# A change to a kernel

A Trainium2 kernel in raw Bass. Each change is traced through the code before it is run; then its result is given, and at the end why.

## The inputs

From the reference program:

~~~python
kernel_name = 'mk_conv_seq_d2_conv_nchw256_r4_32205c'
_drawn_inputs = setup_inputs
def setup_inputs(seed: int=0):
    np.random.seed(seed)
    _w = jnp.asarray
    def _rec_inputs():
        import jax
        import jax.numpy as jnp
        _gk = jax.random.key(seed)
        x = -0.000125 + 0.9999 * jax.random.normal(jax.random.fold_in(_gk, 1), (8, 64, 32, 32), jnp.float32)
        return x
    x = _rec_inputs()
    def _L0_conv_setup():
        import jax, jax.numpy as jnp
        import numpy as np
        HEADS = 8
        DIM_HEAD = 32
        EPS = 1e-05
        key = jax.random.key(seed)
        ks = jax.random.split(key, 4)
        dim = 64
        hidden = HEADS * DIM_HEAD
        x = jax.random.normal(ks[0], (8, dim, 32, 32), dtype=jnp.float32)
        g = jnp.ones((1, dim, 1, 1), jnp.float32)
        b = jnp.zeros((1, dim, 1, 1), jnp.float32)
        w_qkv = jax.random.normal(ks[1], (3 * hidden, dim), dtype=jnp.float32) * dim ** (-0.5)
        w_out = jax.random.normal(ks[2], (dim, hidden), dtype=jnp.float32) * hidden ** (-0.5)
        b_out = jnp.zeros((dim,), jnp.float32)
        return {'x': x, 'g': g, 'b': b, 'w_qkv': w_qkv, 'w_out': w_out, 'b_out': b_out}
    _L0_conv_all = _L0_conv_setup()
    _L0_conv_in = {k: v for k, v in _L0_conv_all.items() if k in ('g', 'b', 'w_qkv', 'w_out', 'b_out')}
    del _L0_conv_all
    def _L1_conv_setup():
        import jax, jax.numpy as jnp
        import numpy as np
        from jax import lax
        BN_EPS = 1e-05
        key = jax.random.key(seed)
        k1, k2 = jax.random.split(key)
        B, C, H, Wd = (32, 64, 56, 56)
        x = jax.random.normal(k1, (B, C, H, Wd), dtype=jnp.float32)
        W = jax.random.normal(k2, (C, C, 3, 3), dtype=jnp.float32) * 0.05
        gamma = jnp.ones((C,), dtype=jnp.float32)
        beta = jnp.zeros((C,), dtype=jnp.float32)
        return {'x': x, 'W': W, 'gamma': gamma, 'beta': beta}
    _L1_conv_all = _L1_conv_setup()
    _L1_conv_in = {k: v for k, v in _L1_conv_all.items() if k in ('W', 'gamma', 'beta')}
    del _L1_conv_all
    return {'x': x, 'L0_conv_g': _L0_conv_in['g'], 'L0_conv_b': _L0_conv_in['b'], 'L0_conv_w_qkv': _L0_conv_in['w_qkv'], 'L0_conv_w_out': _L0_conv_in['w_out'], 'L0_conv_b_out': _L0_conv_in['b_out'], 'L1_conv_W': _L1_conv_in['W'], 'L1_conv_gamma': _L1_conv_in['gamma'], 'L1_conv_beta': _L1_conv_in['beta']}
def setup_inputs(seed=0):
    import zlib
    import numpy as np
    out = dict(_drawn_inputs(seed))
    spreads = {'L0_conv_g': (1.0, 0.2),
     'L0_conv_b': (0.0, 0.1),
     'L0_conv_b_out': (0.0, 0.1),
     'L1_conv_gamma': (1.0, 0.2),
     'L1_conv_beta': (0.0, 0.1)}
    factors = {}
    for name, (base, spread) in spreads.items():
        noise = np.random.default_rng([zlib.crc32(name.encode()), seed]).standard_normal(out[name].shape)
        drawn = base * np.exp(spread * noise) if base else spread * noise
        out[name] = jnp.asarray(drawn.astype(out[name].dtype))
    for name, factor in factors.items():
        out[name] = (out[name] * factor).astype(out[name].dtype)
    return out
~~~

## The kernel

This version passes the check below. Parts that the changes do not touch are left out, as marked.

~~~python
import concourse.bass as bass
from concourse import mybir
from contextlib import ExitStack
def attention_then_binary_conv(nc, x, ln_g, ln_b, w_qkv, w_out, b_out, conv_w, bn_gamma, bn_beta, out):
    f32, bf16, f16 = mybir.dt.float32, mybir.dt.bfloat16, mybir.dt.float16
    ALU, ACT, AX = mybir.AluOpType, mybir.ActivationFunctionType, mybir.AxisListType
    B, C, H, W = x.shape
    P = 128
    N = H * W
    HID = w_out.shape[1]
    DH = 32
    HEADS = HID // DH
    NT = HID // P
    HPT = P // DH
    PAIRS = B // 2
    BANK = 512
    HALVES = N // BANK
    UNITS = PAIRS * HALVES
    CH = N // P
    CPB = CH // HALVES
    GROUPS = CH // 2
    TAPS = conv_w.shape[2] * conv_w.shape[3]
    ROWS = H // HALVES
    SCALE = float(DH) ** -0.5
    LN_EPS = BN_EPS = 1e-5
    LAST = B - 1
# ... lines 27 to 36 stand in the diff
    two = range(2)
    with ExitStack() as ctx:
        def sb(name, shape, dt=f32):
            return ctx.enter_context(nc.sbuf_tensor(name, shape, dt))
        def sem(name):
            return ctx.enter_context(nc.semaphore(name))
        ident = sb("ident", [P, P])
# ... lines 44 to 46 left out
        fold = sb("fold", [P, 2, C])
        fold_neg = sb("fold_neg", [P, 2, C])
        unfold = sb("unfold", [P, P])
# ... lines 50 to 52 left out
        head_mask = sb("head_mask", [P, HPT])
        t_mask = sb("t_mask", [C, 2, C])
        t_keys = sb("t_keys", [C, 2, C])
        t_all = sb("t_all", [C, 2, C])
        w_in = sb("w_in", [P, 3 * NT, C])
        wo_in = sb("wo_in", [C, HID])
        wc_in = sb("wc_in", [C, 2, C * TAPS])
        vec_rows = sb("vec_rows", [5, 2, C])
        vec = sb("vec", [P, 7])
        G_, B_, BO_, GA_, BE_, X1_, OUT_ = range(7)
        w_t = sb("w_t", [C, 3 * HID])
        wqv = sb("wqv", [P, 2 * NT, P])
        wk_hi = sb("wk_hi", [P, HID], bf16)
        wk_lo = sb("wk_lo", [P, HID], bf16)
        wk_max = sb("wk_max", [P, 2, HID], bf16)
        wo_heads = sb("wo_heads", [P, NT, HPT, C])
        u_all = sb("u_all", [P, HEADS, UZ])
        wc_flat = sb("wc_flat", [P, TAPS, C], bf16)
        wc_t = sb("wc_t", [P, 2, 6, C], bf16)
# ... lines 72 to 78 left out
        S = sb("S", [P, B, N], bf16)
        XT = sb("XT", [P, B, CH, 2, C], bf16)
        mx = sb("mx", [P, 2, NT], bf16)
        E = sb("E", [P, 2, CH, HID])
        e_lo = sb("e_lo", [P, 2, CH, HID], bf16)
        PT = sb("PT", [P, NT, P])
        rz = sb("rz", [P, NT])
        R = sb("R", [P, NT, 2, C])
        MM = sb("MM", [P, B, 2, C], bf16)
        SG = sb("SG", [P, B, H + 2, W + 2], bf16)
        Y = sb("Y", [P, N], f16)
        ST = sb("ST", [P, PAIRS, HALVES, 6])
        MV = sb("MV", [P, 2])
        bn = sb("bn", [P, 5])
        BN_SPREAD, BN_LN, BN_INV, BN_SCALE, BN_SHIFT = (slice(i, i + 1) for i in range(5))
        ps = ctx.enter_context(nc.psum_tensor("ps", [P, 8, BANK], f32))
# ... lines 95 to 107 stand in the diff
        m_ps = ps[:, 7, BANK // 2:BANK // 2 + P]
        f_ps = [banks(0), banks(2)]
        c_ps = [banks(4), banks(6), banks(0), banks(2)]
        fs_ps = ps[:, 4, 0:3]
        x_loaded = [sem(f"x_loaded{n}") for n in range(PAIRS + 1)]
        w_loaded, wo_loaded, wc_loaded = sem("w_loaded"), sem("wo_loaded"), sem("wc_loaded")
        vec_loaded, vec_ready = sem("vec_loaded"), sem("vec_ready")
        ident_zeroed, ident_ready, mats_ready = sem("ident_zeroed"), sem("ident_ready"), sem("mats_ready")
        dve_const, cst_ready, mask_ready = sem("dve_const"), sem("cst_ready"), sem("mask_ready")
        wct_zeroed, sg_zeroed = sem("wct_zeroed"), sem("sg_zeroed")
        wt_done, wt_ready, t_built = sem("wt_done"), sem("wt_ready"), sem("t_built")
        wvo_done, wo_ready, wv_ready = sem("wvo_done"), sem("wo_ready"), sem("wv_ready")
        wk_done, wkh_ready, wkl_ready, wkm_ready = sem("wk_done"), sem("wkh_ready"), sem("wkl_ready"), sem("wkm_ready")
        wqv_done, wqv_ready, u_done, u_ready, uz_ready = (
            sem("wqv_done"), sem("wqv_ready"), sem("u_done"), sem("u_ready"), sem("uz_ready"))
        ct_done, ct_kept, wct_ready = sem("ct_done"), sem("ct_kept"), sem("wct_ready")
        centered, squared, var_done, lnv_ready, rstd_ready = (
            sem("centered"), sem("squared"), sem("var_done"), sem("lnv_ready"), sem("rstd_ready"))
        scaled, hi_ready, lo_ready, xt_done = sem("scaled"), sem("hi_ready"), sem("lo_ready"), sem("xt_done")
        stacked = [sem(f"stacked{q}") for q in range(PAIRS)]
        xt_kept = [sem(f"xt_kept{s}") for s in two]
        xt_zeroed = sem("xt_zeroed")
        k_ready = [sem(f"k_ready{t}") for t in range(NT)]
        max_ready = [sem(f"max_ready{t}") for t in range(NT)]
        row_done, row_ready = sem("row_done"), sem("row_ready")
        kt_ready, exp_ready, elo_ready = sem("kt_ready"), sem("exp_ready"), sem("elo_ready")
# ... lines 134 to 146 left out
        def _(sp):
# ... lines 148 to 170 left out
            for n, (q, part) in enumerate(OUT_PARTS):
                by_pool = n in POOL_PARTS
                sp.wait_ge(o_pool if by_pool else o_dve, sum((m in POOL_PARTS) == by_pool for m in range(n + 1)))
                sp.dma_start(out_d[q, :, part], XN[:, q, part]).then_inc(stored, 16)
            sp.wait_ge(stored, 16 * len(OUT_PARTS))
        @block.gpsimd
        def _(pool):
            nc.gpsimd.memset(ident[:], 0.0).then_inc(ident_zeroed, 1)
            pool.wait_ge(ident_zeroed, 1)
            nc.gpsimd.affine_select(out=ident[:], in_=ident[:], compare_op=ALU.not_equal, fill=1.0, base=0,
# ... lines 181 to 184 left out
            nc.gpsimd.memset(wc_t[:], 0.0).then_inc(wct_zeroed, 1)
            pool.wait_ge(wkh_ready, 1)
            for s in two:
                nc.gpsimd.tensor_copy(wk_max[:, s, :], wk_hi[:]).then_inc(wkm_ready, 1)
            for q in range(PAIRS):
# ... lines 190 to 207 stand in the diff
                nc.gpsimd.tensor_tensor(XN[:, q, part], XN[:, q, part], X[:, q, part], ALU.add).then_inc(o_pool, 1)
        @block.scalar
        def _(act):
            act.dma_start(w_in[:], w_d).then_inc(w_loaded, 16)
            act.dma_start(wo_in[:], w_out).then_inc(wo_loaded, 16)
            act.dma_start(wc_in[:], conv_w.rearrange("o i h w -> o (i h w)").unsqueeze(1)
                          .broadcast_to([C, 2, C * TAPS])).then_inc(wc_loaded, 16)
            nc.scalar.preload_act_table_set("natural_log_exp_and_others")
            def square(n):
                act.wait_ge(centered, n + 1)
                if n >= 2:
                    act.wait_ge(var_done, n - 1)
                nc.scalar.activation(sq[:, n % 2, :], pc[n % PC], ACT.Square).then_inc(squared, 1)
            def inverse_std(n):
                act.wait_ge(var_done, n + 1)
                nc.scalar.activation(lnv[:, n % 2, :], pv[n % 2], ACT.Ln, bias=eps[:, 0:1]).then_inc(lnv_ready, 1)
                act.wait_ge(lnv_ready, n + 1)
                if n >= 2:
                    act.wait_ge(scaled, n - 1)
                nc.scalar.activation(rstd[:, n % 2, :], lnv[:, n % 2, :], ACT.Exp, scale=-0.5).then_inc(rstd_ready, 1)
            def keep_xt(n):
                q, h = n // HALVES, n % HALVES
                act.wait_ge(xt_done, n + 1)
                nc.scalar.copy(XT[:, 2 * q:2 * q + 2, h * CPB:(h + 1) * CPB].rearrange("p b k e c -> p (k e) b c"),
                               xt_ps[n % 2].rearrange("p (k b c) -> p k b c", b=2, c=C)).then_inc(xt_kept[n % 2], 1)
            def row(b):
                act.wait_ge(row_done, b + 1)
                act.wait_ge(wkm_ready, 2)
                nc.scalar.activation(wk_max[0:1, b % 2, :], row_ps, ACT.Copy, scale=-1.0 if b % 2 else 1.0
                                     ).then_inc(row_ready, 1)
# ... lines 238 to 271 stand in the diff
                    act.wait_ge(d_done, b - 1)
                nc.scalar.activation(E[:, b % 2, 2 * g:2 * g + 2, :].rearrange("p k j -> p (k j)"), kt_ps[g % 2],
                                     ACT.Exp).then_inc(exp_ready, 1)
            def keep_pt(b):
                act.wait_ge(d_done, b + 1)
                if b:
                    act.wait_ge(r_done, b)
                nc.scalar.copy(PT[:].rearrange("p t c -> p (t c)"), d_ps).then_inc(pt_ready, 1)
            def scale_r(b):
                act.wait_ge(rz_ready, b + 1)
                if b >= 2:
                    act.wait_ge(m_done, b // 2)
                for t in range(NT):
                    nc.scalar.activation(R[:, t, b % 2, :], r_ps[:, t, 0:C], ACT.Copy, scale=rz[:, t:t + 1]
                                         ).then_inc(r_ready, 1)
            for b in range(B):
# ... lines 288 to 300 stand in the diff
                half = slice(d * C, d * C + C)
                nc.scalar.activation(SG[half, 2 * q + d, 1:H + 1, 1:W + 1],
                                     X[half, q, :].rearrange("p (h w) -> p h w", h=H), ACT.Sign,
                                     bias=vec[half, X1_:X1_ + 1]).then_inc(sg_ready, 1)
            def keep_y(h):
                act.wait_ge(conv_done, h + 1)
                nc.scalar.copy(Y[:, h * BANK:(h + 1) * BANK], c_ps[0][:, h * BANK:(h + 1) * BANK]).then_inc(y_ready, 1)
            act.wait_ge(vec_ready, 2)
            keep_pt(LAST - 1)
            signs(0, 0)
            scale_r(LAST - 1)
            signs(0, 1)
            keep_pt(LAST)
            signs(1, 0)
            scale_r(LAST)
            signs(1, 1)
            for d in two:
# ... lines 318 to 320 left out
            for d in two:
# ... lines 322 to 327 left out
            nc.scalar.activation(bn[:, BN_INV], bn[:, BN_LN], ACT.Exp, scale=-0.5).then_inc(bn_act, 1)
            act.wait_ge(affine_ready, 1)
            for q, part in OUT_PARTS:
                src = Y[:, part] if q == 0 else c_ps[q][:, part]
                nc.scalar.activation(XN[:, q, part], src, ACT.Identity, bias=bn[:, BN_SHIFT], scale=bn[:, BN_SCALE]
                                     ).then_inc(t_ready, 1)
        @block.vector
        def _(dve):
            nc.vector.memset(mean_mat[:], 0.0).then_inc(mats_ready, 1)
            nc.vector.memset(eps[:], LN_EPS).then_inc(dve_const, 1)
            dve.wait_ge(mats_ready, 1)
            for d in two:
                nc.vector.memset(mean_mat[d * C:d * C + C, d * C:d * C + C], 1.0 / C).then_inc(mats_ready, 1)
            dve.wait_ge(ident_ready, 1)
# ... lines 342 to 355 stand in the diff
            dve.wait_ge(cst_ready, 2)
            for row in (0, C):
                nc.vector.memset(cst[row:row + 1, 0:1], 0.0).then_inc(cst_ready, 1)
                nc.vector.memset(cst[row:row + 1, 1:2], -1.0).then_inc(cst_ready, 1)
            nc.vector.memset(cst[C:C + 1, 2:3], 0.0).then_inc(cst_ready, 1)
# ... lines 361 to 363 left out
            for g in range(HPT):
                nc.vector.memset(head_mask[g * DH:(g + 1) * DH, g:g + 1], 1.0).then_inc(mask_ready, 1)
            for d in two:
                nc.vector.tensor_copy(t_mask[:, d, :], ident[0:C, 0:C]).then_inc(mask_ready, 1)
            dve.wait_ge(mask_ready, 1 + HPT + 2)
            nc.vector.memset(t_mask[0:1], -1.0).then_inc(mask_ready, 1)
            dve.wait_ge(mask_ready, 1 + HPT + 3)
            nc.vector.memset(t_mask[0:1, :, 0:1], 0.0).then_inc(mask_ready, 1)
            nc.vector.memset(u_all[:, :, C:UZ], 0.0).then_inc(uz_ready, 1)
# ... lines 373 to 382 stand in the diff
            nc.vector.tensor_scalar(t_all[:], t_mask[:], vec[0:C, G_:G_ + 1], None, ALU.mult).then_inc(t_built, 1)
# ... lines 384 to 398 stand in the diff
                dve.wait_ge(rstd_ready, n + 1)
                nc.vector.tensor_tensor(XN[:, q, part], pc[n % PC], rstd[:, n % 2, :], ALU.mult).then_inc(scaled, 1)
            def split_x(n):
                q, h = n // HALVES, n % HALVES
                part = slice(h * BANK, (h + 1) * BANK)
                dve.wait_ge(scaled, n + 1)
                if n == 0:
                    dve.wait_ge(cst_ready, 8)
                if n >= 4:
                    dve.wait_ge(xt_done, n - 3)
                    dve.wait_ge(stacked[q - 2], 64)
                nc.vector.tensor_scalar(x_hi[:, q % 2, part], XN[:, q, part], gate, const_hi, ALU.mult, ALU.add
                                        ).then_inc(hi_ready, 1)
                dve.wait_ge(hi_ready, n + 1)
                nc.vector.scalar_tensor_tensor(x_lo[:, q % 2, part], XN[:, q, part], gate,
                                               x_hi[:, q % 2, part], op0=ALU.mult, op1=ALU.subtract
                                               ).then_inc(lo_ready, 1)
            def keep_xt(n):
                q, h = n // HALVES, n % HALVES
                dve.wait_ge(xt_done, n + 1)
                nc.vector.tensor_copy(XT[:, 2 * q:2 * q + 2, h * CPB:(h + 1) * CPB]
                                      .rearrange("p b k e c -> p (k e) b c"),
                                      xt_ps[n % 2].rearrange("p (k b c) -> p k b c", b=2, c=C)
                                      ).then_inc(xt_kept[n % 2], 1)
            def row_max(b, t):
                dve.wait_ge(k_ready[t], b + 1)
# ... lines 425 to 445 stand in the diff
                    dve.wait_ge(d_done, b - 1)
                half = slice(h * CPB, (h + 1) * CPB)
                e = E[:, b % 2, half, :].rearrange("p k j -> p (k j)")
                nc.vector.tensor_tensor(e_lo[:, b % 2, half, :].rearrange("p k j -> p (k j)"), e,
                                        e.bitcast(bf16)[:, 1::2], ALU.subtract).then_inc(elo_ready, 1)
            def reciprocal_z(b):
                dve.wait_ge(r_done, b + 1)
                if b:
                    dve.wait_ge(r_ready, b * 2)
                nc.vector.reciprocal(rz[:].unsqueeze(2), r_ps[:, :, C:UZ]).then_inc(rz_ready, 1)
            def split_m(q):
                dve.wait_ge(m_done, q + 1)
                for d in two:
                    m = m_ps[:, d * C:(d + 1) * C]
                    nc.vector.tensor_scalar(MM[:, 2 * q + d, 0, :], m, mask_of[d], None, ALU.mult).then_inc(mm_hi, 1)
                    dve.wait_ge(mm_hi, 2 * q + d + 1)
                    nc.vector.scalar_tensor_tensor(MM[:, 2 * q + d, 1, :], m, mask_of[d], MM[:, 2 * q + d, 0, :],
                                                   op0=ALU.mult, op1=ALU.subtract).then_inc(mm_ready, 1)
            def add_input(q):
                dve.wait_ge(f_done[q % 2], q // 2 + 1)
                nc.vector.scalar_tensor_tensor(X[:, q, :], XN[:, q, :], vec[:, G_:G_ + 1], f_ps[q % 2],
                                               op0=ALU.mult, op1=ALU.add).then_inc(x1_ready, 1)
            def statistics(q, h):
                part = slice(h * BANK, (h + 1) * BANK)
                if q == 0:
                    dve.wait_ge(y_ready, h + 1)
                else:
                    dve.wait_ge(conv_done, HALVES * q + h + 1)
                nc.vector.bn_stats(ST[:, q, h, :], Y[:, part] if q == 0 else c_ps[q][:, part]).then_inc(st_ready, 1)
            for b in range(B):
                if b + 1 < B:
                    row_max(b + 1, 0)
# ... lines 478 to 490 stand in the diff
            add_input(1)
            add_input(2)
            reciprocal_z(LAST)
            split_m(3)
            add_input(3)
# ... lines 496 to 501 left out
            nc.vector.tensor_tensor(bn[:, BN_SCALE], bn[:, BN_INV], vec[:, GA_:GA_ + 1], ALU.mult
                                    ).then_inc(scale_ready, 1)
            dve.wait_ge(scale_ready, 1)
            nc.vector.scalar_tensor_tensor(bn[:, BN_SHIFT], fs_ps[:, 0:1], bn[:, BN_SCALE], vec[:, OUT_:OUT_ + 1],
                                           op0=ALU.mult, op1=ALU.add).then_inc(affine_ready, 1)
            for n, (q, part) in enumerate(OUT_PARTS):
                if n not in POOL_PARTS:
                    dve.wait_ge(t_ready, n + 1)
                    nc.vector.tensor_tensor(XN[:, q, part], XN[:, q, part], X[:, q, part], ALU.add
                                            ).then_inc(o_dve, 1)
        @block.tensor
        def _(pe):
            def center(n):
                q, h = n // HALVES, n % HALVES
                pe.wait_ge(x_loaded[n if q == 0 else q + 1], 16)
                if n >= PC:
                    pe.wait_ge(scaled, n - PC + 1)
                nc.tensor.matmul(pc[n % PC], center_mat[:], X[:, q, h * BANK:(h + 1) * BANK], start=True, stop=True
                                 ).then_inc(centered, 1)
            def variance(n):
                pe.wait_ge(squared, n + 1)
                if n >= 2:
                    pe.wait_ge(lnv_ready, n - 1)
                nc.tensor.matmul(pv[n % 2], mean_mat[:], sq[:, n % 2, :], start=True, stop=True
                                 ).then_inc(var_done, 1)
            def transpose_x(n):
                q, h = n // HALVES, n % HALVES
                pe.wait_ge(lo_ready, n + 1)
                if n >= 2:
                    pe.wait_ge(xt_kept[n % 2], n // 2)
                for k in range(CPB):
                    for e, src in enumerate((x_hi, x_lo)):
                        last = nc.tensor.transpose(xt_ps[n % 2][:, (2 * k + e) * P:(2 * k + e + 1) * P],
                                                   src[:, q % 2, (h * CPB + k) * P:(h * CPB + k + 1) * P],
                                                   ident_bf[:])
                last.then_inc(xt_done, 1)
# ... lines 538 to 544 stand in the diff
                last.then_inc(k_ready[t], 1)
# ... lines 546 to 551 stand in the diff
                last.then_inc(row_done, 1)
            def keys_t(b, g):
                if g == 0:
                    pe.wait_ge(row_ready, b + 1)
                if b * GROUPS + g >= 2:
                    pe.wait_ge(exp_ready, b * GROUPS + g - 1)
                for k in (2 * g, 2 * g + 1):
                    dst = kt_ps[g % 2][:, (k % 2) * HID:(k % 2 + 1) * HID]
                    chunk = S[:, b, k * P:(k + 1) * P]
                    nc.tensor.matmul(dst, chunk, wk_max[:, b % 2, :], start=True, stop=False)
                    last = nc.tensor.matmul(dst, chunk, wk_lo[:], start=False, stop=True)
                last.then_inc(kt_ready, 1)
            def context(b):
                if b:
                    pe.wait_ge(pt_ready, b)
                pe.wait_ge(exp_ready, (b + 1) * GROUPS)
# ... lines 568 to 572 left out
                for h in two:
                    pe.wait_ge(elo_ready, 2 * b + h + 1)
                    for k in range(h * CPB, (h + 1) * CPB):
                        d = k % 2
                        last = nc.tensor.matmul(d_ps[d * C:d * C + C, :], XT[:, b, k, 0, :], e_lo[:, b % 2, k, :],
                                                start=False, stop=(k >= CH - 2))
# ... lines 579 to 585 stand in the diff
                for h in range(HEADS):
                    t, g = h // HPT, h % HPT
                    last = nc.tensor.matmul(r_ps[g * DH:(g + 1) * DH, t, :], PT[:, t, g * DH:(g + 1) * DH],
                                            u_all[:, h, :], start=True, stop=True)
                last.then_inc(r_done, 1)
            def matrix(q):
                pe.wait_ge(r_ready, 4 * q + 4)
                for t in range(NT):
# ... lines 594 to 679 stand in the diff
                for h in range(HALVES):
                    for e in two:
                        for d in two:
                            last = nc.tensor.matmul(f_ps[q % 2][d * C:d * C + C, h * BANK:(h + 1) * BANK],
                                                    MM[:, 2 * q + d, e, :],
                                                    S[:, 2 * q + d, h * BANK:(h + 1) * BANK],
                                                    start=(e == 0), stop=(e == 1))
                last.then_inc(f_done[q % 2], 1)
            def convolve(q, h):
# ... lines 689 to 692 left out
                for k in range(6):
                    r, c = h * ROWS + k // 3, k % 3
                    for d in two:
                        last = nc.tensor.matmul(c_ps[q][d * C:d * C + C, h * BANK:(h + 1) * BANK],
                                                wc_t[:, d, k, :], SG[:, 2 * q + d, r:r + ROWS, c:c + W],
# ... lines 698 to 730 stand in the diff
            project(LAST)
            convolve(0, 0)
            matrix(3)
            convolve(0, 1)
            apply_matrix(3)
            pe.wait_ge(pt_ready, B)
            pe.wait_ge(mm_ready, B)
# ... lines 738 to 740 left out
            fold_mat, fold_neg_mat = fold[:].rearrange("p d c -> p (d c)"), fold_neg[:].rearrange("p d c -> p (d c)")
# ... lines 742 to 746 left out
            nc.tensor.matmul(fs_ps[:, 2:3], unfold[:], MV[:, 0:1], start=True, stop=True).then_inc(fold_done, 1)
# ... lines 748 to 765 left out
~~~

## The check

Each version is built for the chip and then run in the instruction-level simulator with its race detector on. The run must end, and the outputs must be finite and agree with the reference within bounds. A version can fail by a data race, a semaphore race, a deadlock, NaN or inf, wrong values, a read of memory that it has not written, or a refusal by the build. The simulator fills memory that was never written with NaN and refuses most reads of bytes that still belong to an earlier tile.

## Change 1, to the kernel above

~~~diff
--- before.py
+++ after.py
@@ -27,10 +27,10 @@
     UZ = C + 1
     OUT_PARTS = [(n // HALVES, slice(n % HALVES * BANK, (n % HALVES + 1) * BANK)) for n in range(PAIRS * HALVES)]
     POOL_PARTS = (3, 6)
-    XT_BY_ACT = (1, 3, 5)
-    PC = 3
+    XT_BY_ACT = (1, 3, 5, 6, 7)
+    PC = 4
     WARM = 7
-    TAPS_FIRST = 5
+    TAPS_FIRST = 8
     x_d = x.rearrange("(q b) c h w -> q (b c) (h w)", b=2)
     out_d = out.rearrange("(q b) c h w -> q (b c) (h w)", b=2)
     w_d = w_qkv.rearrange("(k p) i -> p k i", p=P)
@@ -95,13 +95,11 @@
         def banks(a, n=2):
             return ps[:, a:a + n, :].rearrange("p a n -> p (a n)")
         pc = [ps[:, n, :] for n in range(PC)]
-        prep = ps[:, 3, :]
         pv = [ps[:, 4, :], ps[:, 5, :]]
         xt_ps = [ps[:, 6, :].bitcast(bf16), ps[:, 7, :].bitcast(bf16)]
-        prep_b = ps[:, 6, :]
-        prep_c = ps[:, 7, :]
-        k_ps = [banks(2), banks(0)]
-        row_ps = ps[0:1, 2, 0:HID]
+        w_ps, o_ps = ps[:, 6, :], ps[:, 7, :]
+        k_ps = [banks(0), banks(2)]
+        row_ps = ps[0:1, 4, 0:HID]
         kt_ps = [ps[:, 4, :], ps[:, 5, :]]
         d_ps = ps[:, 6, 0:HID]
         r_ps = ps[:, 7, 0:NT * UZ].rearrange("p (t c) -> p t c", c=UZ)
@@ -190,18 +188,17 @@
                 for s in two:
                     pool.wait_ge(xt_kept[s], q + 1)
                 nc.gpsimd.memset(XT[:, 2 * q:2 * q + 2, :, 1, 0:1], 0.0).then_inc(xt_zeroed, 1)
-                if q == 2:
-                    pool.wait_ge(ct_kept, 2)
-                    pool.wait_ge(wct_zeroed, 1)
-                    copied = 0
-                    for d in two:
-                        own, ahead = slice(d * C, d * C + C), slice(C - d * C, P - d * C)
-                        for half, place, row in ((own, 0, 0), (ahead, 0, 1), (ahead, 3, 2)):
-                            if copied:
-                                pool.wait_ge(wct_ready, copied)
-                            nc.gpsimd.tensor_copy(wc_t[half, d, place:place + 3, :], wc_flat[half, 3 * row:3 * row + 3]
-                                                  ).then_inc(wct_ready, 1)
-                            copied += 1
+            pool.wait_ge(ct_kept, 2)
+            pool.wait_ge(wct_zeroed, 1)
+            copied = 0
+            for d in two:
+                own, ahead = slice(d * C, d * C + C), slice(C - d * C, P - d * C)
+                for half, place, row in ((own, 0, 0), (ahead, 0, 1), (ahead, 3, 2)):
+                    if copied:
+                        pool.wait_ge(wct_ready, copied)
+                    nc.gpsimd.tensor_copy(wc_t[half, d, place:place + 3, :], wc_flat[half, 3 * row:3 * row + 3]
+                                          ).then_inc(wct_ready, 1)
+                    copied += 1
             for n in POOL_PARTS:
                 q, part = OUT_PARTS[n]
                 pool.wait_ge(t_ready, n + 1)
@@ -238,34 +235,25 @@
             act.wait_ge(dve_const, 1)
             square(0)
             square(1)
-            inverse_std(0)
-            square(2)
-            act.wait_ge(wvo_done, 1)
-            nc.scalar.copy(w_t[:, 2 * HID:3 * HID], prep_b[0:C, 0:HID]).then_inc(wv_ready, 1)
-            inverse_std(1)
-            square(3)
-            for n in range(2, UNITS):
+            for n in range(UNITS):
                 inverse_std(n)
-                if n == 2:
-                    act.wait_ge(wqv_done, 1)
-                    nc.scalar.copy(wqv[:].rearrange("p t s -> p (t s)"), prep).then_inc(wqv_ready, 1)
-                if n == 4:
-                    act.wait_ge(u_done, 1)
-                    nc.scalar.activation(u_all[:, :, 0:C], prep.rearrange("p (h c) -> p h c", c=C), ACT.Copy,
-                                         scale=SCALE).then_inc(u_ready, 1)
-                if n == 5:
-                    act.wait_ge(ct_done, 1)
-                    nc.scalar.activation(wc_flat[:, 0:TAPS_FIRST].rearrange("p t c -> p (t c)"),
-                                         prep[:, 0:TAPS_FIRST * C], ACT.Sign).then_inc(ct_kept, 1)
-                if n == 6:
-                    act.wait_ge(ct_done, 2)
-                    nc.scalar.activation(wc_flat[:, TAPS_FIRST:TAPS].rearrange("p t c -> p (t c)"),
-                                         prep[:, 0:(TAPS - TAPS_FIRST) * C], ACT.Sign).then_inc(ct_kept, 1)
                 if n + 2 < UNITS:
                     square(n + 2)
+                if n == 1:
+                    act.wait_ge(wqv_done, 1)
+                    nc.scalar.copy(wqv[:].rearrange("p t s -> p (t s)"), w_ps).then_inc(wqv_ready, 1)
                 if n - 2 in XT_BY_ACT:
                     keep_xt(n - 2)
             row(0)
+            def out_weights():
+                act.wait_ge(u_done, 1)
+                act.wait_ge(uz_ready, 3)
+                nc.scalar.activation(u_all[:, :, 0:C], o_ps.rearrange("p (h c) -> p h c", c=C), ACT.Copy,
+                                     scale=SCALE).then_inc(u_ready, 1)
+            def tap_signs(part, first, end):
+                act.wait_ge(ct_done, part + 1)
+                nc.scalar.activation(wc_flat[:, first:end].rearrange("p t c -> p (t c)"),
+                                     o_ps[:, 0:(end - first) * C], ACT.Sign).then_inc(ct_kept, 1)
             def exp(b, g):
                 act.wait_ge(kt_ready, b * GROUPS + g + 1)
                 if b >= 2:
@@ -288,13 +276,23 @@
                 if b >= 2:
                     keep_pt(b - 2)
                 exp(b, 0)
+                if b == 0:
+                    keep_xt(UNITS - 2)
                 exp(b, 1)
+                if b == 0:
+                    keep_xt(UNITS - 1)
                 exp(b, 2)
+                if b == 0:
+                    out_weights()
                 if b >= 2:
                     scale_r(b - 2)
                 exp(b, 3)
+                if b == 1:
+                    tap_signs(0, 0, TAPS_FIRST)
                 if b + 1 < B:
                     row(b + 1)
+                if b == 1:
+                    tap_signs(1, TAPS_FIRST, TAPS)
             def signs(q, d):
                 act.wait_ge(sg_zeroed, 2)
                 act.wait_ge(x1_ready, q + 1)
@@ -342,14 +340,6 @@
             dve.wait_ge(mats_ready, 3)
             nc.vector.tensor_tensor(center_mat[:], ident[:], mean_mat[:], ALU.subtract).then_inc(mats_ready, 1)
             nc.vector.tensor_copy(ident_bf[:], ident[:]).then_inc(dve_const, 1)
-            nc.vector.tensor_tensor(unfold[:, 0:C], ident[:, 0:C], ident[:, C:P], ALU.add).then_inc(dve_const, 1)
-            dve.wait_ge(dve_const, 3)
-            for d in two:
-                nc.vector.tensor_scalar(fold[:, d, :], unfold[:, 0:C], 0.5, None, ALU.mult).then_inc(dve_const, 1)
-                nc.vector.tensor_scalar(fold_neg[:, d, :], unfold[:, 0:C], -0.5, None, ALU.mult).then_inc(dve_const, 1)
-            dve.wait_ge(dve_const, 7)
-            nc.vector.tensor_tensor(unfold[:], ident[:], fold[:].rearrange("p d c -> p (d c)"),
-                                    ALU.subtract).then_inc(dve_const, 1)
             nc.vector.memset(cst[:], 1.0).then_inc(cst_ready, 1)
             dve.wait_ge(cst_ready, 1)
             nc.vector.memset(const_hi, 0.0).then_inc(cst_ready, 1)
@@ -373,10 +363,18 @@
             dve.wait_ge(uz_ready, 1)
             for row in (0, C):
                 nc.vector.memset(u_all[row:row + 1, :, C:UZ], -1.0).then_inc(uz_ready, 1)
+            nc.vector.tensor_tensor(unfold[:, 0:C], ident[:, 0:C], ident[:, C:P], ALU.add).then_inc(dve_const, 1)
+            dve.wait_ge(dve_const, 3)
+            for d in two:
+                nc.vector.tensor_scalar(fold[:, d, :], unfold[:, 0:C], 0.5, None, ALU.mult).then_inc(dve_const, 1)
+                nc.vector.tensor_scalar(fold_neg[:, d, :], unfold[:, 0:C], -0.5, None, ALU.mult).then_inc(dve_const, 1)
+            dve.wait_ge(dve_const, 7)
+            nc.vector.tensor_tensor(unfold[:], ident[:], fold[:].rearrange("p d c -> p (d c)"),
+                                    ALU.subtract).then_inc(dve_const, 1)
             dve.wait_ge(wt_done, 1)
-            nc.vector.tensor_copy(w_t[:, 0:2 * HID], prep[0:C, :]).then_inc(wt_ready, 1)
+            nc.vector.tensor_copy(w_t[:, 0:2 * HID], w_ps[0:C, :]).then_inc(wt_ready, 1)
             dve.wait_ge(wvo_done, 1)
-            nc.vector.tensor_copy(vec[:, 0:5], prep_c[:, P:P + 5]).then_inc(vec_ready, 1)
+            nc.vector.tensor_copy(vec[:, 0:5], o_ps[:, HID + P:HID + P + 5]).then_inc(vec_ready, 1)
             dve.wait_ge(vec_ready, 1)
             dve.wait_ge(mask_ready, 1 + HPT + 4)
             nc.vector.tensor_scalar(t_keys[:], t_mask[:], vec[0:C, G_:G_ + 1], None, ALU.mult).then_inc(t_built, 1)
@@ -384,15 +382,17 @@
             dve.wait_ge(t_built, 2)
             nc.vector.tensor_scalar(t_all[:, :, 0:1], vec[0:C, B_:B_ + 1].unsqueeze(1).broadcast_to([C, 2, 1]),
                                     -1.0, None, ALU.mult).then_inc(t_built, 1)
-            nc.vector.tensor_tensor(wo_heads[:], prep_c[:, 0:P].rearrange("p (t c) -> p t c", c=C).unsqueeze(2)
+            nc.vector.tensor_copy(w_t[:, 2 * HID:3 * HID], o_ps[0:C, 0:HID]).then_inc(wv_ready, 1)
+            nc.vector.tensor_tensor(wo_heads[:], o_ps[:, HID:HID + P].rearrange("p (t c) -> p t c", c=C).unsqueeze(2)
                                     .broadcast_to([P, NT, HPT, C]),
                                     head_mask[:].unsqueeze(1).unsqueeze(3).broadcast_to([P, NT, HPT, C]),
                                     ALU.mult).then_inc(wo_ready, 1)
-            nc.vector.tensor_tensor(vec[:, X1_:X1_ + 1], vec[:, B_:B_ + 1], vec[:, BO_:BO_ + 1], ALU.add
-                                    ).then_inc(vec_ready, 1)
-            dve.wait_ge(vec_ready, 2)
-            nc.vector.tensor_tensor(vec[:, OUT_:OUT_ + 1], vec[:, X1_:X1_ + 1], vec[:, BE_:BE_ + 1], ALU.add
-                                    ).then_inc(vec_ready, 1)
+            def vector_sums():
+                nc.vector.tensor_tensor(vec[:, X1_:X1_ + 1], vec[:, B_:B_ + 1], vec[:, BO_:BO_ + 1], ALU.add
+                                        ).then_inc(vec_ready, 1)
+                dve.wait_ge(vec_ready, 2)
+                nc.vector.tensor_tensor(vec[:, OUT_:OUT_ + 1], vec[:, X1_:X1_ + 1], vec[:, BE_:BE_ + 1], ALU.add
+                                        ).then_inc(vec_ready, 1)
             def normalise(n):
                 q, h = n // HALVES, n % HALVES
                 part = slice(h * BANK, (h + 1) * BANK)
@@ -425,21 +425,22 @@
                 if b >= 2:
                     dve.wait_ge(row_done, b - 1)
                 nc.vector.tensor_reduce(mx[:, b % 2, t:t + 1], k_ps[t], AX.X, ALU.max).then_inc(max_ready[t], 1)
-            for n in range(UNITS):
+            for n in range(UNITS - 2):
                 normalise(n)
                 split_x(n)
                 if n == 1:
                     dve.wait_ge(wk_done, 1)
-                    nc.vector.tensor_copy(wk_hi[:], prep_c[:, 0:HID]).then_inc(wkh_ready, 1)
+                    nc.vector.tensor_copy(wk_hi[:], o_ps[:, 0:HID]).then_inc(wkh_ready, 1)
                     dve.wait_ge(wkh_ready, 1)
-                    nc.vector.tensor_tensor(wk_lo[:], prep_c[:, 0:HID], wk_hi[:], ALU.subtract).then_inc(wkl_ready, 1)
+                    nc.vector.tensor_tensor(wk_lo[:], o_ps[:, 0:HID], wk_hi[:], ALU.subtract).then_inc(wkl_ready, 1)
                 if n >= 2 and n - 2 not in XT_BY_ACT:
                     keep_xt(n - 2)
-                if n == UNITS - 2:
-                    row_max(0, 0)
+            normalise(UNITS - 2)
+            keep_xt(UNITS - 4)
+            row_max(0, 0)
+            normalise(UNITS - 1)
             row_max(0, 1)
-            for n in (UNITS - 2, UNITS - 1):
-                keep_xt(n)
+            split_x(UNITS - 2)
             def split_lo(b, h):
                 dve.wait_ge(exp_ready, b * GROUPS + 2 * h + 2)
                 if b >= 2:
@@ -478,13 +479,17 @@
                     row_max(b + 1, 1)
                 if b >= 4 and b % 2 == 0:
                     split_m(b // 2 - 2)
+                if b >= 2:
+                    reciprocal_z(b - 2)
+                if b == 0:
+                    split_x(UNITS - 1)
+                if b == 1:
+                    vector_sums()
                 if b:
                     split_lo(b - 1, 1)
+                if b == LAST:
+                    add_input(0)
                 split_lo(b, 0)
-                if b >= 2:
-                    reciprocal_z(b - 2)
-            dve.wait_ge(vec_ready, 3)
-            add_input(0)
             split_lo(LAST, 1)
             split_m(2)
             reciprocal_z(LAST - 1)
@@ -538,7 +543,8 @@
             def keys(b, t):
                 if b:
                     pe.wait_ge(max_ready[t], b)
-                    pe.wait_ge(row_ready, b)
+                if b % 2 == 0:
+                    pe.wait_ge(stacked[b // 2], 64)
                 for h in two:
                     last = nc.tensor.matmul(k_ps[t][:, h * BANK:(h + 1) * BANK], wk_hi[:, t * P:(t + 1) * P],
                                             S[:, b, h * BANK:(h + 1) * BANK], start=True, stop=True)
@@ -546,6 +552,8 @@
             def max_row(b):
                 for t in range(NT):
                     pe.wait_ge(max_ready[t], b + 1)
+                if b:
+                    pe.wait_ge(exp_ready, b * GROUPS - 1)
                 for t in range(NT):
                     last = nc.tensor.matmul(row_ps[:, t * P:(t + 1) * P], mx[:, b % 2, t:t + 1], ident_bf[:],
                                             start=True, stop=True)
@@ -579,7 +587,9 @@
                 last.then_inc(d_done, 1)
             def project(b):
                 pe.wait_ge(pt_ready, b + 1)
-                if b:
+                if b == 0:
+                    pe.wait_ge(ct_kept, 2)
+                else:
                     pe.wait_ge(r_ready, b * 2)
                 if b >= 2:
                     pe.wait_ge(mm_ready, b // 2 * 2)
@@ -594,86 +604,74 @@
                     last = nc.tensor.matmul(m_ps, wqv[:, t, :], R[:, t].rearrange("p b c -> p (b c)"), start=(t == 0),
                                             stop=(t == NT - 1))
                 last.then_inc(m_done, 1)
+            def make_keys_weights():
+                pe.wait_ge(t_built, 3)
+                pe.wait_ge(wt_ready, 1)
+                pe.wait_ge(wv_ready, 1)
+                pe.wait_ge(wo_ready, 1)
+                nc.tensor.matmul(o_ps[:, 0:HID], t_keys[:].rearrange("c d s -> c (d s)"), w_t[:, 0:HID],
+                                 start=True, stop=True).then_inc(wk_done, 1)
+            def make_query_value_weights():
+                for j in range(2 * NT):
+                    last = nc.tensor.matmul(w_ps[:, j * P:(j + 1) * P], w_t[:, HID + j * P:HID + (j + 1) * P],
+                                            t_all[:].rearrange("c d s -> c (d s)"), start=True, stop=True)
+                last.then_inc(wqv_done, 1)
+            def make_out_weights():
+                pe.wait_ge(xt_kept[1], UNITS // 2)
+                for t in range(NT):
+                    last = nc.tensor.matmul(o_ps[:, t * HPT * C:(t + 1) * HPT * C], wqv[:, NT + t, :],
+                                            wo_heads[:, t].rearrange("p h c -> p (h c)"), start=True, stop=True)
+                last.then_inc(u_done, 1)
+            def transpose_taps(first, end):
+                taps = wc_in[:].rearrange("o d (i t) -> o t (d i)", t=TAPS)
+                for k in range(first, end):
+                    last = nc.tensor.transpose(o_ps[:, (k - first) * C:(k - first + 1) * C], taps[:, k, :],
+                                               ident[0:C, 0:C])
+                last.then_inc(ct_done, 1)
             pe.wait_ge(mats_ready, 3)
             for _ in range(WARM):
                 nc.tensor.matmul(ps[:, 7, 0:P], mean_mat[:], mean_mat[:], start=True, stop=True)
             pe.wait_ge(mats_ready, 4)
             center(0)
-            center(1)
             pe.wait_ge(w_loaded, 16)
             for j in range(2 * NT):
-                last = nc.tensor.transpose(prep[0:C, j * P:(j + 1) * P], w_in[:, (NT + j) % (2 * NT), :], ident[:])
+                last = nc.tensor.transpose(w_ps[0:C, j * P:(j + 1) * P], w_in[:, (NT + j) % (2 * NT), :], ident[:])
             last.then_inc(wt_done, 1)
+            center(1)
+            variance(0)
             for t in range(NT):
-                nc.tensor.transpose(prep_b[0:C, t * P:(t + 1) * P], w_in[:, 2 * NT + t, :], ident[:])
+                nc.tensor.transpose(o_ps[0:C, t * P:(t + 1) * P], w_in[:, 2 * NT + t, :], ident[:])
             pe.wait_ge(wo_loaded, 16)
             for t in range(NT):
-                nc.tensor.transpose(prep_c[:, t * C:(t + 1) * C], wo_in[:, t * P:(t + 1) * P], ident[0:C, 0:C])
-            variance(0)
+                nc.tensor.transpose(o_ps[:, HID + t * C:HID + (t + 1) * C], wo_in[:, t * P:(t + 1) * P],
+                                    ident[0:C, 0:C])
             pe.wait_ge(vec_loaded, 5 * 16)
-            nc.tensor.transpose(prep_c[:, P:P + 5], vec_rows[:].rearrange("v d c -> v (d c)"), ident[0:5, 0:5]
-                                ).then_inc(wvo_done, 1)
+            nc.tensor.transpose(o_ps[:, HID + P:HID + P + 5], vec_rows[:].rearrange("v d c -> v (d c)"),
+                                ident[0:5, 0:5]).then_inc(wvo_done, 1)
             variance(1)
             center(2)
-            def make_keys_weights():
-                pe.wait_ge(t_built, 3)
-                pe.wait_ge(wt_ready, 1)
-                pe.wait_ge(vec_ready, 1)
-                pe.wait_ge(wo_ready, 1)
-                nc.tensor.matmul(prep_c[:, 0:HID], t_keys[:].rearrange("c d s -> c (d s)"), w_t[:, 0:HID],
-                                 start=True, stop=True).then_inc(wk_done, 1)
-            def make_query_value_weights():
-                pe.wait_ge(wv_ready, 1)
-                for j in range(2 * NT):
-                    last = nc.tensor.matmul(prep[:, j * P:(j + 1) * P], w_t[:, HID + j * P:HID + (j + 1) * P],
-                                            t_all[:].rearrange("c d s -> c (d s)"), start=True, stop=True)
-                last.then_inc(wqv_done, 1)
-            def make_out_weights():
-                pe.wait_ge(wqv_ready, 1)
-                for t in range(NT):
-                    last = nc.tensor.matmul(prep[:, t * HPT * C:(t + 1) * HPT * C], wqv[:, NT + t, :],
-                                            wo_heads[:, t].rearrange("p h c -> p (h c)"), start=True, stop=True)
-                last.then_inc(u_done, 1)
-            def transpose_taps(first, end):
-                pe.wait_ge(wc_loaded, 16)
-                taps = wc_in[:].rearrange("o d (i t) -> o t (d i)", t=TAPS)
-                for k in range(first, end):
-                    last = nc.tensor.transpose(prep[:, (k - first) * C:(k - first + 1) * C], taps[:, k, :],
-                                               ident[0:C, 0:C])
-                last.then_inc(ct_done, 1)
             center(3)
             make_keys_weights()
             make_query_value_weights()
             for n in range(2, UNITS):
                 variance(n)
-                if n == 3:
-                    make_out_weights()
-                if n == 4:
-                    pe.wait_ge(u_ready, 1)
-                    transpose_taps(0, TAPS_FIRST)
-                if n == 5:
-                    pe.wait_ge(ct_kept, 1)
-                    transpose_taps(TAPS_FIRST, TAPS)
+                if n + 2 < UNITS:
+                    center(n + 2)
+                if n == 2:
+                    pe.wait_ge(wqv_ready, 1)
                 if n == 3:
                     pe.wait_ge(wkl_ready, 1)
+                if n == UNITS - 1:
+                    pe.wait_ge(scaled, UNITS - 2)
+                    keys(0, 0)
                 transpose_x(n - 2)
-                if n + 2 < UNITS:
-                    center(n + 2)
-                if n == UNITS - 2:
-                    pe.wait_ge(ct_kept, 2)
-                    pe.wait_ge(scaled, UNITS - 2)
-                    pe.wait_ge(wkh_ready, 1)
-                    pe.wait_ge(stacked[0], 64)
-                    keys(0, 0)
             pe.wait_ge(scaled, UNITS)
             keys(0, 1)
+            pe.wait_ge(lnv_ready, UNITS)
             max_row(0)
-            for n in (UNITS - 2, UNITS - 1):
-                transpose_x(n)
-            pe.wait_ge(lnv_ready, UNITS)
-            pe.wait_ge(wkl_ready, 1)
-            pe.wait_ge(uz_ready, 3)
-            pe.wait_ge(u_ready, 1)
+            keys(1, 0)
+            keys(1, 1)
+            transpose_x(UNITS - 2)
             def apply_matrix(q):
                 pe.wait_ge(mm_ready, 2 * q + 2)
                 pe.wait_ge(x1_ready, max(q - 1, 0))
@@ -698,33 +696,38 @@
                                                 start=(k == 0), stop=(k == 5))
                 last.then_inc(conv_done, 1)
             for b in range(B):
-                if b + 1 < B:
-                    if (b + 1) % 2 == 0:
-                        pe.wait_ge(stacked[(b + 1) // 2], 64)
-                    keys(b + 1, 0)
-                    keys(b + 1, 1)
                 keys_t(b, 0)
                 if b >= 4 and b % 2 == 0:
                     matrix(b // 2 - 2)
                 keys_t(b, 1)
-                if b == 2:
-                    pe.wait_ge(xt_kept[1], UNITS // 2)
                 if b >= 2:
                     project(b - 2)
                 keys_t(b, 2)
+                if b == 0:
+                    transpose_x(UNITS - 1)
                 keys_t(b, 3)
+                if b == 0:
+                    make_out_weights()
+                if b == 1:
+                    pe.wait_ge(u_ready, 1)
+                    pe.wait_ge(wc_loaded, 16)
+                    transpose_taps(0, TAPS_FIRST)
                 if b + 1 < B:
                     max_row(b + 1)
+                if b + 2 < B:
+                    keys(b + 2, 0)
+                    keys(b + 2, 1)
+                if b >= LAST - 1:
+                    apply_matrix(b - LAST + 1)
                 if b == 1:
                     pe.wait_ge(xt_kept[0], UNITS // 2)
-                if b == LAST:
-                    pe.wait_ge(row_ready, B)
-                    apply_matrix(0)
                 if b:
                     context(b - 1)
+                if b == 1:
+                    pe.wait_ge(ct_kept, 1)
+                    transpose_taps(TAPS_FIRST, TAPS)
             pe.wait_ge(wct_ready, 6)
             matrix(2)
-            apply_matrix(1)
             project(LAST - 1)
             context(LAST)
             apply_matrix(2)
~~~

### Trace

1. Hunks in order.
 - Constants: XT_BY_ACT adds 6 and 7, PC is 4, TAPS_FIRST is 8.
 - PSUM: pc in banks 0-3, `w_ps` bank 6, `o_ps` bank 7, k_ps swapped to banks 0-1 and 2-3, `row_ps` moved to bank 4.
 - Pool: the tap block leaves `q == 2` and follows the loop.
 - ACT: prologue reordered; `out_weights`, `tap_signs`, `keep_xt(6)` and `keep_xt(7)` enter the batch loop.
 - DVE: fold ops later, the value part of w_t copied here, `vector_sums` later, the last units reordered, `reciprocal_z` earlier, `add_input(0)` in the loop, the `vec_ready` 3 wait gone.
 - PE: preparation in banks 6 and 7, keys two batches ahead, waits changed in keys, max_row and project, apply_matrix 0 and 1 in the loop.

2. Sizes: B=8, UNITS=8, HID=256, GROUPS=4, TAPS=9. o_ps holds 256+128+5=389 columns, then 8·64=512 for eight taps; each fits one 512-column bank. No SBUF tensor grows.

3. Can `make_keys_weights` overwrite o_ps during DVE reads? DVE copies vec, then the value weights (`wv_ready`), then wo_heads (`wo_ready`); PE waits on both. `t_built` 3 comes after the `vec_ready` wait. w_ps is rewritten only after `wt_ready`. Closed, with no PE/DVE bank conflict.

4. Do xt tiles overwrite preparation? At n=2 PE waits `wqv_ready` before transpose_x(0) enters bank 6. At n=3 it waits `wkl_ready` before transpose_x(1) enters bank 7; wk_lo itself waits wkh_ready, so both reads are done and keys may use wk_hi.

5. Prologue progress. variance(0) needs square(0), and center(0) precedes it. ACT trip 0 runs inverse_std(0), then square(2), needing centered 3, which center(2) supplies after variance(1). Trip 1 runs inverse_std(1), square(3) and the wqv copy, whose producer precedes variance(2). center(4) waits scaled 1, so pc[0] is free. At n=5 center(7) waits scaled 4. ACT keeps units 1, 3, 5 at trips 3, 5, 7; PE makes each at the same trip. No circle.

6. The tail of the units. At n=7 PE waits scaled 6 and writes keys(0,0) into banks 0-1, which held units 4 and 5. keys(0,1) follows scaled 8, when banks 2-3 (units 6, 7) are free. DVE runs normalise(6), keep_xt(4) (xt_done 5, made at n=6), row_max(0,0), normalise(7), row_max(0,1), split_x(6). rstd_ready 8 comes from inverse_std(7), before ACT blocks in keep_xt(5). split_x(6) waits xt_done 3 and `stacked[1]`, protecting the x_hi slot.

7. Row in bank 4: pv[0] was last read by Ln of unit 6, and `lnv_ready` 8 precedes max_row(0). For b=1 the wait is `exp_ready` 3, whose third exp is (0,2), bank 4's last use; (0,3) lies in bank 5. For b=7 it is 27, exp(6,2). keys_t(b,0) waits `row_ready` b+1 before rewriting bank 4. The dropped row_ready waits in keys and at LAST guarded the old bank 2; keys now share no bank with the row.

8. Does batch 0 circle? PE runs keys_t 0, 1, 2 (needs exp 1), transpose_x(7), keys_t 3 (needs exp 2), make_out_weights. ACT runs exp 0, keep_xt(6), exp 1, keep_xt(7), exp 2, out_weights, exp 3, row(1). transpose_x(7) needs split_x(7), which DVE issues after row_max(1,·), whose keys PE already issued, and before split_lo(0,0). xt_kept[1] is 3 by then. make_out_weights waits xt_kept[1] 4, so bank 7 is read out. ACT can always advance.

9. xt_kept[0] now takes three DVE increments and one from ACT. Could order be ambiguous? transpose_x(6) waits value 3, and ACT waits xt_done 7 before the fourth. xt_kept[1] is all ACT. Ordered.

10. Taps at batch 1. PE waits u_ready 1 and wc_loaded, then transposes eight taps into bank 7. ACT reads them after exp(1,3), then row(2), then the ninth. PE runs max_row(2), keys(3,·), context(0), waits ct_kept 1, and transposes the ninth. context(0) needs elo_ready 2, from DVE exp waits 2 and 4. Nothing waits backwards. project(0) waits ct_kept 2 before r_ps enters bank 7. u_all's last column is covered by ACT's uz_ready 3 wait before u_ready. Pool waits ct_kept only after its four xt_zeroed memsets, so context's xt_zeroed waits do not depend on taps.

11. keys two ahead: keys(2,0) at b=0 waits max_ready[0] 2, after row_max(1,0), and stacked[1]. keys(6,·) at b=4 waits stacked[3], filled after split_x(7). row_max(b) still waits row_done b-1 for the mx slot.

12. reciprocal_z earlier, at b=4: DVE runs split_m(0), then waits r_done 3. PE issues matrix(0) after keys_t(4,0); project(2) waits mm_ready 2 and pt_ready 3. keep_pt(2) needs d_done 3, from context(2) at batch 3, fed by split_lo(2,1) in DVE batch 3. keys_t(4,1) needs only exp(3,3). r_ready 4 comes from ACT batch 3. No circle; PE and DVE alternate on bank 7 through mm_ready, r_done and r_ready.

13. apply_matrix(0) at b=6 writes banks 0-1: max_row(7) just waited both max_ready counts at 8, so the final row_max reads are over. apply_matrix(1) at b=7 needs mm_ready 4, from split_m(1) in batch 6. add_input(0) in DVE batch 7 waits f_done[0], signalled in PE batch 6. apply_matrix(2) waits x1_ready 1. The epilogue then feeds project(6), context(7) and the signs in agreeing order.

14. The removed `dve.wait_ge(vec_ready, 3)`: is vec's OUT_ column still ordered before BN_SHIFT reads it? vector_sums runs at b=1 and later DVE elo_ready increments gate context on PE; d_done, pt_ready and r_done lead back to DVE's reciprocal_z wait. The Trainium skill calls VectorE a strict FIFO, and says an intervening op removes the stale same-engine read. Many intervene, and the chain reaches DVE. X1_ keeps ACT's vec_ready 2 wait. fold and unfold are produced early in DVE's stream and used last; any wait in the omitted lines is not judged.

15. No fault remains. The riskiest new access is max_row's row in bank 4 between key tiles, closed by `pe.wait_ge(exp_ready, b * GROUPS - 1)` and keys_t's row_ready wait. The weakest link is the dropped vec_ready 3, ordered transitively. The forecast is a pass.

Verdict before the run: it passes the check (chance of passing: 86 in 100).

### Result

The version passed the check. It also gave the right result on a Trainium2 chip.

## Why change 1 passed

A near version deadlocked:

~~~text
DeadlockException: Deadlock detected!
simulate(): machine quiescent with 42 timeline(s) still parked — deadlock:
  core 0 I-1182: parked on SemWait { wait: SyncWait { sync_type: semaphore, id: 167, ant_name: Some("mm_ready"), wait_mode: sem_ge_imm, wait_value: Some(2), wait_reg: None }, receive_overhead_ns: 29 }
  core 0 I-159: parked on SemWait { wait: SyncWait { sync_type: semaphore, id: 185, ant_name: Some("t_ready"), wait_mode: sem_ge_imm, wait_value: Some(4), wait_reg: None }, receive_overhead_ns: 35 }
[cut]
~~~

From that version to this one:

~~~diff
--- before.py
+++ after.py
@@ -478,8 +478,8 @@
                     row_max(b + 1, 0)
                     row_max(b + 1, 1)
-                if b >= 2:
-                    reciprocal_z(b - 2)
                 if b >= 4 and b % 2 == 0:
                     split_m(b // 2 - 2)
+                if b >= 2:
+                    reciprocal_z(b - 2)
                 if b == 0:
                     split_x(UNITS - 1)
~~~

The place that the near version shows can break is DVE's order at the top of batch 4. `split_m(b // 2 - 2)` stands before `reciprocal_z(b - 2)`, so DVE runs split_m(0) first. It needs m_done 1, and PE issues matrix(0) before project(2). Its two `mm_ready` increments then satisfy project(2)'s `pe.wait_ge(mm_ready, b // 2 * 2)`, value 2. project(2) raises r_done to 3, which reciprocal_z(2) awaits.

The near version swaps the two calls. DVE would wait for r_done 3 before it can give mm_ready 2, while PE waits for mm_ready 2 before it can give r_done 3. The message parks I-1182 on `mm_ready` with value 2. That is likely project(2)'s wait, because project(3) and apply_matrix(0) ask for the same value only later in PE's queue, at b=5 and b=6. `t_ready` 4 fits Pool's wait for part 3, downstream.

The kernel before the change called reciprocal_z after `split_lo(b, 0)`, hence also after split_m. The change moved it earlier but kept it behind split_m.

The deciding rule comes from the code: an engine queue that waits for a value must not hold that value's producer later in the same queue, nor may that producer stand behind another queue's wait for an increment that the first queue gives only after its own wait.

The trace in hindsight. Step 12 decided it: it put split_m(0) ahead of the r_done 3 wait and named project(2)'s mm_ready 2, the exact pair that the near version reverses. The simulator pass settles, for the checker, step 14's doubt about the removed vec_ready 3 wait. The separate chip run gave the right result. Step 14 left the fold and unfold waits in omitted lines unjudged.

To carry over. When a blocking call moves earlier on one engine's queue, check whether another engine's instruction that meets its wait itself waits on an increment the moved call now precedes.
